# A change to a kernel

A Trainium2 kernel in raw Bass. Each change is traced through the code before it is run; then its result is given, and at the end why.

## The inputs

From the reference program:

~~~python
kernel_name = 'mk_gnn_preln_d2_gnn_r64_59b6d0'
~~~

The reference program's inputs, by name, type and shape:

~~~text
x: float32 [100000, 64]
src: int32 [50000]
dst: int32 [50000]
edge_attr_32: float32 [50000, 32]
L0_gnn_u: float32 [16, 1]
L0_gnn_W1: float32 [97, 128]
L0_gnn_b1: float32 [128]
L0_gnn_W2: float32 [128, 64]
L0_gnn_b2: float32 [64]
L1_gnn_W: float32 [64, 64]
L1_gnn_b: float32 [64]
~~~

## The kernel

This version passes the check below. Parts that the changes do not touch are left out, as marked.

~~~python
from contextlib import ExitStack
import concourse.bass as bass
from concourse import mybir
F32 = mybir.dt.float32
I32 = mybir.dt.int32
U32 = mybir.dt.uint32
BF16 = mybir.dt.bfloat16
F16 = mybir.dt.float16
ALU = mybir.AluOpType
ACT = mybir.ActivationFunctionType
AX = mybir.AxisListType
P = 128
N = 100000
E = 50000
FE = 32
D = 64
HID = 128
EPS = 1e-5
COLS = 512
POS = P * COLS
BT = 4
BLK = BT * P
BLOCKS = -(-E // BLK)
PAIRS = BLOCKS // 2
STEP = 1024
# ... lines 26 to 35 stand in the diff
PAD = GROUPS * UNIT
DUMMY = STEP
ROWS = BLOCKS * STEP + DUMMY
# ... lines 39 to 44 left out
XRING = 8
HRING = 2
# ... lines 47 to 57 stand in the diff
    T = nc.dram_tensor("node_table", [ROWS, D], F32).ap()
    rows_src = nc.dram_tensor("rows_src", [3, POS], F32).ap()
    rows_dst = nc.dram_tensor("rows_dst", [1, POS], F32).ap()
    recs = [nc.dram_tensor(f"records{s}", [(BLOCKS + 1) * BLK, REC], F32).ap() for s in range(2)]
    with ExitStack() as ctx:
        def sb(name, shape, dt=F32):
            return ctx.enter_context(nc.sbuf_tensor(name, shape, dt))
        def ps(name, shape):
            return ctx.enter_context(nc.psum_tensor(name, shape, F32))
        def sem(name):
            return ctx.enter_context(nc.semaphore(name))
        def several(name, k):
            return [sem(f"{name}_{b_}") for b_ in range(k)]
        def two(name):
            return several(name, 2)
        ident = sb("ident", [P, P])
        one = sb("one", [P, P])
        one_b = sb("one_b", [P, P], BF16)
# ... lines 76 to 80 left out
        prow_i = sb("prow_i", [P, P], I32)
        flip = sb("flip", [P, 7, P])
        psign_i = sb("psign_i", [P, 1], I32)
# ... lines 84 to 92 stand in the diff
        limit_i = sb("limit_i", [1, GROUPS], I32)
        limit = sb("limit", [1, GROUPS])
# ... lines 95 to 99 left out
        w2_s = sb("w2_s", [P, D])
        b2_bc = sb("b2_bc", [P, D])
        w_s = sb("w_s", [D, 2 * D])
        b_bc = sb("b_bc", [P, D])
        wb_s = sb("wb_s", [D + 1, D])
        wd = sb("wd", [P, 2, D])
# ... lines 106 to 113 stand in the diff
        c_bc = sb("c_bc", [P, D])
        relub = sb("relub", [P, D])
        node_i = sb("node_i", [P, COLS], I32)
# ... lines 117 to 129 left out
        side_in = sb("side_in", [P, 2])
        row_f = sb("row_f", [1, P])
# ... lines 132 to 139 stand in the diff
        gi = [sb(f"gi{s}", [P, COLS], I32) for s in range(2)]
        share = sb("share", [P, COLS])
        sx = sb("sx", [P, COLS], I32)
# ... lines 143 to 145 left out
        bound = sb("bound", [P, SPAN])
        bound_u = sb("bound_u", [P, SPAN])
# ... lines 148 to 154 stand in the diff
        start_row = [sb(f"start_row{s}", [1, GROUPS], I32) for s in range(2)]
        start_f = sb("start_f", [1, GROUPS])
# ... lines 157 to 160 left out
        source_i = sb("source_i", [P, BT], I32)
        stage_i = sb("stage_i", [P, BT], I32)
        c_rows = [sb(f"c_rows{b_}", [96, 2 * BLK]) for b_ in range(2)]
# ... lines 164 to 174 stand in the diff
        mv = [sb(f"mv{b_}", [P, BT, 2]) for b_ in range(2)]
        sd = [sb(f"sd{b_}", [P, BT]) for b_ in range(2)]
        rstd = [sb(f"rstd{b_}", [P, BT]) for b_ in range(2)]
        nmr = [sb(f"nmr{b_}", [P, BT]) for b_ in range(2)]
# ... lines 179 to 185 stand in the diff
        p_m = [ps(f"p_m{b_}", [P, BLK]) for b_ in range(2)]
        p_t = ps("p_t", [P, COLS])
        p_u = ps("p_u", [P, COLS])
# ... lines 189 to 194 stand in the diff
        s_v = sem("vector_step")
        s_src = sem("src_loaded")
# ... lines 197 to 207 left out
        s_base = sem("starts_summed")
# ... lines 209 to 223 left out
        pool_blocks = sem("pool_blocks")
        pe_blocks = sem("pe_blocks")
# ... lines 226 to 237 stand in the diff
        d_in = [two(f"dense_in{s}") for s in range(2)]
        d_out = [several(f"dense_out{s}", ORING) for s in range(2)]
        stat_ok, var_ok, sd_ok, rstd_ok = sem("stat_ok"), sem("var_ok"), sem("sd_ok"), sem("rstd_ok")
        norm_ok, h_ok, ht_ok, hts_ok = sem("norm_ok"), sem("h_ok"), sem("ht_ok"), sem("hts_ok")
        g_dense_in, g_dense_ok, g_dense_out = two("g_dense_in"), two("g_dense_ok"), two("g_dense_out")
        g_row_in, g_row_ok, g_sent = two("g_row_in"), two("g_row_ok"), two("g_sent")
# ... lines 244 to 250 stand in the diff
        for k in range(10, 17):
            turn_from.append(moves % 2)
# ... lines 253 to 257 left out
        block = ctx.enter_context(nc.Block())
        def as_row(c):
# ... lines 260 to 274 stand in the diff
                return at.rearrange("(b p t) d -> p b (t d)", b=2, p=P)
            return at.rearrange("(s p) d -> p s d", p=P)
        def looped_rows(table, m):
            return table[bass.ds(STEP * m, STEP), :].rearrange("(q p t) d -> p q (t d)", p=P, t=2)
        def buf_rows(tile, b_=0):
            return tile[:, b_, :].rearrange("p (q r) -> p q r", q=4)
        def pair_rows(tile, side):
            if side == 0:
# ... lines 283 to 289 stand in the diff
            sp.wait_ge(s_pad, 1)
            full = HALF_E // COLS
# ... lines 292 to 296 left out
            for to, of in ((0, 0), (1, 2), (2, 1)):
                sp.dma_start(w1_s[FE * to:FE * (to + 1), :], W1[FE * of:FE * (of + 1), :]).then_inc(s_w, 16)
# ... lines 299 to 301 left out
            sp.dma_start(w2_s[:, :], W2).then_inc(s_w, 16)
# ... lines 303 to 305 left out
            sp.dma_start(b_bc[:, :], b.partition_broadcast(P)).then_inc(s_w, 16)
# ... lines 307 to 315 left out
            for s in range(2):
                sp.dma_start(recs[s][BLOCKS * BLK:, :].rearrange("(p t) r -> p (t r)", t=BT), pad_rec[:, 0:BT * REC]).then_inc(s_tail, 16)
            for t in (T, out):
                sp.dma_start(t[BLOCKS * STEP:ROWS, :].rearrange("(p c) d -> p (c d)", p=P), pad_rec[:, :]).then_inc(s_tail, 16)
# ... lines 320 to 326 left out
            def windows(side, m):
                g = BLOCKS * side + m
                starts = start_row[side][0:1, PER * m:PER * (m + 1) if side == 0 else PER * m + PER // 2]
                _, at = nc.values_load_multi_w_load_instructions(starts, engines=[mybir.EngineType.SP], min_val=0, max_val=E,
# ... lines 331 to 353 left out
            for k in range(2):
                for r in range(3):
                    sp.dma_start(c_rows[k][FE * r:FE * (r + 1), :],
                                 rows_src[r, 2 * BLK * k:2 * BLK * (k + 1)].partition_broadcast(FE)).then_inc(rows_in[k], 16)
            for n in range(BLOCKS + SRC_PUT + 2):
                if n == SRC_WIN:
                    sp.wait_ge(s_preset, WRING)
# ... lines 361 to 368 left out
            for b_ in range(ORING):
                sp.wait_ge(d_out[0][b_], 16 * ((PAIRS - 1 - b_) // ORING + 1))
            sp.sem_inc(table_ok, 1)
            sp.wait_ge(s_fast, 1)
            with sp.If(sp.value_load(fast[0:1, 0:1], min_val=0, max_val=1)):
# ... lines 374 to 380 left out
                for b_ in range(ORING):
                    sp.wait_ge(d_out[1][b_], 16 * ((PAIRS - 1 - b_) // ORING + 1))
            with sp.Else():
                def dense(side, table, to):
                    def step(n):
# ... lines 386 to 392 left out
                        sp.dma_start(looped_rows(to, n), buf_rows(dout[0])).then_inc(g_dense_out[side], 16)
                        sp.wait_ge(g_dense_out[side], 16 * (n + 1))
                        sp.sem_inc(sp_steps, 1)
                    with nc.sync.Fori(0, BLOCKS - 1) as n:
                        step(n)
# ... lines 398 to 408 stand in the diff
                    sp.wait_ge(rec_out[slot], 16 * ((BLOCKS - 1 - slot) // RRING + 1))
# ... lines 410 to 422 left out
                with nc.sync.Fori(0, BLOCKS) as n:
                    sp.dma_start(c_rows[0][0:D, 0:BLK], rows_dst[0, bass.ds(BLK * n, BLK)].partition_broadcast(D)).then_inc(g_c, 16)
                    sp.wait_ge(g_rec, n + 1)
                    sp.dma_start(recs[1][bass.ds(BLK * n, BLK), 0:D].rearrange("(p t) d -> p t d", t=BT), whole[:, :, :]).then_inc(g_stored, 16)
# ... lines 427 to 430 left out
        def _(pool):
            g = nc.gpsimd
            step = [0]
            def link(ins):
                step[0] += 1
                ins.then_inc(s_pool, 1)
                pool.wait_ge(s_pool, step[0])
# ... lines 438 to 440 left out
            for m in range(7):
                g.iota(flip[:, m, :].bitcast(I32), [[2 ** (6 - m), P]], base=64, channel_multiplier=0).then_inc(s_flip, 1)
            pool.wait_ge(s_flip, 7)
            link(g.memset(dn_i[:, :], PAD))
            g.memset(ds_i[:, :], 0).then_inc(s_dpad, 1)
# ... lines 446 to 475 left out
            g.tensor_copy(ds_f[:, :], ds_i[:, :]).then_inc(s_dplane, 1)
# ... lines 477 to 480 left out
            pool.wait_ge(s_signs, SPAN)
            link(g.tensor_scalar(less[:, 1:SPAN + 1], signs[:, :], 0.5, COLS / 2, ALU.mult, ALU.add))
            g.tensor_tensor(in_group[:, :], less[:, 1:SPAN + 1], less[:, 0:SPAN], ALU.subtract).then_inc(s_above, 1)
# ... lines 484 to 489 left out
            link(g.tensor_tensor(over[:, 0:LAST], start_f[:, 1:LAST + 1], start_f[:, 0:LAST], ALU.subtract))
# ... lines 491 to 504 stand in the diff
                    pool.wait_ge(turned, n - XRING + 1)
                for t in range(BT):
                    g.indirect_dma_start(
                        out=xa[n % XRING][:, t, 0:FE], out_offset=None, in_=edge_attr,
                        in_offset=bass.IndirectOffsetOnAxis(ap=gi[0][:, BT * n + t:BT * n + t + 1], axis=0)).then_inc(gathered[n % XRING], 16)
            def gather_x(n):
                k = BLOCKS + n
                if n < XRING:
                    pool.wait_ge(turned, k - XRING + 1)
                else:
                    pool.wait_ge(h_ok, n - XRING + 1)
                for t in range(BT):
                    g.indirect_dma_start(
                        out=xa[k % XRING][:, t, :], out_offset=None, in_=T,
                        in_offset=bass.IndirectOffsetOnAxis(ap=gi[1][:, BT * n + t:BT * n + t + 1], axis=0)).then_inc(gathered[k % XRING], 16)
# ... lines 520 to 525 stand in the diff
                pool.wait_ge(table_ok, 1)
                for n in range(BLOCKS):
                    gather_x(n)
            with pool.Else():
                def scatter(side, table):
                    with g.Fori(0, BLOCKS) as n:
                        pool.wait_ge(g_row_ok[side], n + 1)
                        pool.sem_inc(pool_blocks, 1)
                        for t in range(BT):
                            g.indirect_dma_start(
                                out=table, out_offset=bass.IndirectOffsetOnAxis(ap=stage_i[:, t:t + 1], axis=0),
                                in_=whole[:, t, :], in_offset=None, compute_op=ALU.add).then_inc(g_sent[side], 16)
                    pool.wait_ge(g_sent[side], 16 * BT * BLOCKS)
                scatter(0, T)
                with g.Fori(0, BLOCKS) as n:
                    pool.wait_ge(g_edge, n + 1)
                    pool.sem_inc(pool_blocks, 1)
                    for t in range(BT):
                        g.indirect_dma_start(
                            out=source_i[:, t:t + 1], out_offset=None, in_=src.rearrange("(e a) -> e a", a=1),
                            in_offset=bass.IndirectOffsetOnAxis(ap=stage_i[:, t:t + 1], axis=0)).then_inc(g_source, 16)
                    pool.wait_ge(g_source, 16 * BT * (n + 1))
                    pool.sem_inc(pool_blocks, 1)
                    for t in range(BT):
                        g.indirect_dma_start(
                            out=xa[0][:, t, :], out_offset=None, in_=T,
                            in_offset=bass.IndirectOffsetOnAxis(ap=source_i[:, t:t + 1], axis=0)).then_inc(g_x, 16)
                scatter(1, out)
        @block.scalar
        def _(act):
# ... lines 556 to 572 left out
            act.wait_ge(s_base, 1)
# ... lines 574 to 577 left out
            def scale_attr(n):
                act.wait_ge(gathered[n % XRING], 16 * BT * (n // XRING + 1))
# ... lines 580 to 583 left out
            def upper_windows(m):
                g = BLOCKS + m
                starts = start_row[1][0:1, PER * m + PER // 2:PER * (m + 1)]
                _, at = nc.values_load_multi_w_load_instructions(starts, engines=[mybir.EngineType.Activation], min_val=0, max_val=E,
                                                                 skip_runtime_bounds_check_because="each start is a count of rows, lowered to its limit on the chip")
                for n in range(AHEAD + 1) if m == 0 else [min(m + AHEAD, BLOCKS - 1)]:
                    stored = BLOCKS + n
                    act.wait_ge(rec_out[stored % RRING], 16 * (stored // RRING + 1))
                act.wait_ge(expanded, g - WRING + 1)
                for q in range(PER // 2):
                    s.dma_start(win[g % WRING][0:WP, PER // 2 + q, :], recs[1][bass.ds(at[q], WP), :]).then_inc(win_in[g % WRING], 16)
            def load_rows(k):
                act.wait_ge(feats_ok, 2 * k - 2)
                for r in range(3):
                    s.dma_start(c_rows[k % 2][FE * r:FE * (r + 1), :],
                                rows_src[r, 2 * BLK * k:2 * BLK * (k + 1)].partition_broadcast(FE)).then_inc(rows_in[k % 2], 16)
            def hidden(n):
                act.wait_ge(z_ok, n + 1)
                if n >= 2:
# ... lines 603 to 622 stand in the diff
            act.wait_ge(s_pt[0], 15)
# ... lines 624 to 635 left out
            for n in range(BLOCKS + SRC_REC):
# ... lines 637 to 642 left out
                if n == 3:
                    act.wait_ge(s_base, 2)
                    for h, row in enumerate(p_s[0]):
# ... lines 646 to 655 stand in the diff
                s.activation(sd[n % 2][:, :], mv[n % 2][:, :, 1], ACT.Sqrt, bias=eps_t[:, :]).then_inc(sd_ok, 1)
# ... lines 657 to 665 left out
            def take_turned(n):
# ... lines 667 to 669 left out
                s.copy(agg[n % 2][:, :], p_g[n % 2][:, 0:2 * P]).then_inc(hts_ok, 1)
            act.wait_ge(s_fast, 1)
            with act.If(act.value_load(fast[0:1, 0:1], min_val=0, max_val=1)):
                for n in range(BLOCKS + DST_WIN):
                    if valid(n - 1):
                        normalize(n - 1)
                    if valid(n):
# ... lines 677 to 687 stand in the diff
            with act.Else():
# ... lines 689 to 697 left out
        def _(dve):
            step = [0]
            v = nc.vector
            def link(ins):
                step[0] += 1
                ins.then_inc(s_v, 1)
                dve.wait_ge(s_v, step[0])
# ... lines 705 to 715 left out
            def row_of_empty():
                dve.wait_ge(s_w, 192)
                link(v.scalar_tensor_tensor(bias_z[:, :], w1u[:, :], u_s[:, 0:1], b1_s[:, :], ALU.mult, ALU.add))
                v.tensor_scalar(r0[:, :], bias_z[:, :].to_broadcast([P, P]), 0.0, None, ALU.max).then_inc(s_r0, 1)
# ... lines 720 to 732 left out
            def three_parts(row, at):
                link(v.tensor_copy(part_b[0][:, :], row[:, :]))
                link(v.tensor_tensor(part_f[0][:, :], row[:, :], part_b[0][:, :], ALU.subtract))
                link(v.tensor_copy(part_b[1][:, :], part_f[0][:, :]))
                link(v.tensor_tensor(part_f[1][:, :], part_f[0][:, :], part_b[1][:, :], ALU.subtract))
                link(v.tensor_scalar(part_f[1][:, :], part_f[1][:, :], ident[:, at + 2:at + 3], None, ALU.mult))
                link(v.scalar_tensor_tensor(part_f[2][:, :], part_b[1][:, :], ident[:, at + 1:at + 2], part_f[1][:, :], ALU.mult, ALU.add))
                link(v.scalar_tensor_tensor(part_f[1][:, :], part_b[0][:, :], ident[:, at + 0:at + 1], part_f[2][:, :], ALU.mult, ALU.add))
# ... lines 741 to 754 stand in the diff
                link(v.tensor_copy(low_node[:, :], low_node_i[:, 0:1]))
                link(v.tensor_scalar(bound_u[:, :], span_f[:, :], low_node[:, 0:1], None, ALU.add))
                v.tensor_scalar(bound[:, :], bound_u[:, :], float(UNIT), UNIT / 2 - 0.5, ALU.mult, ALU.add).then_inc(s_bound, 1)
            def rows_above():
                for k in range(SPAN):
                    v.tensor_scalar(above[:, k, :], group_of[:, :], bound_u[:, k:k + 1], None, ALU.is_gt)
                dve.wait_ge(s_signs, SPAN * 2)
                link(v.tensor_scalar(less[:, 1:SPAN + 1], signs[:, :], 0.5, COLS / 2, ALU.mult, ALU.add))
                v.tensor_tensor(in_group[:, :], less[:, 1:SPAN + 1], less[:, 0:SPAN], ALU.subtract).then_inc(s_above, 1)
# ... lines 764 to 771 left out
            def beside_turn(t):
# ... lines 773 to 788 left out
                elif t == 7:
                    weights_turned()
# ... lines 791 to 799 stand in the diff
                    dve.wait_ge(s_rows1, 1)
                    v.reduce_sum(wrong[0:1, 1:2], over[:, 0:LAST], AX.X)
# ... lines 802 to 820 left out
            def sort(to_turn, turned_by, beside=lambda t: None):
# ... lines 822 to 839 left out
                def exchange_halves(d, of=None, half_of=None, last=False, turned_next=False):
# ... lines 841 to 848 left out
                    first, _ = pairs(first_b, d)
                    apart, _ = pairs(apart_b, d)
# ... lines 851 to 907 left out
            def prepare(side, ka, kb):
# ... lines 909 to 925 left out
                if side == 0:
# ... lines 927 to 932 left out
                    v.tensor_scalar(hb[:, :], ha[:, :], -1.0, 1.0, ALU.mult, ALU.add).then_inc(s_row, 1)
# ... lines 934 to 952 left out
            def scans(n):
# ... lines 954 to 961 left out
                first = carry[:, 0:1] if n == 0 else feats[(n - 1) % 2][:, BLK - 1:BLK]
                v.tensor_tensor_scan(f[0:64, :], c[0:64, at:at + BLK], p_g[n % 2][0:64, :], first[0:64],
# ... lines 964 to 1006 stand in the diff
                if b_ == 0:
# ... lines 1008 to 1010 left out
                to = p_e[side][m % len(p_e[side])]
                if side == 0:
                    ins = v.tensor_tensor(dout[pair_ % ORING][:, b_, :], to[:, :], din[pair_ % 2][:, b_, :], ALU.add)
# ... lines 1014 to 1019 stand in the diff
                if valid(n - SRC_ADD):
# ... lines 1021 to 1032 stand in the diff
                    group_starts()
                    v.reduce_sum(wrong1[:, :], wrong[:, :], AX.X).then_inc(s_wrong, 1)
                if n == 5:
                    dve.wait_ge(s_wsum, 1)
                    v.tensor_scalar(fast[:, :], p_u[0:1, COLS - 1:COLS], 0.0, None, ALU.is_equal).then_inc(s_fast, 1)
# ... lines 1038 to 1040 left out
            with dve.If(dve.value_load(fast[0:1, 0:1], min_val=0, max_val=1)):
                def moments(n):
                    k = BLOCKS + n
                    dve.wait_ge(gathered[k % XRING], 16 * BT * (k // XRING + 1))
# ... lines 1045 to 1051 left out
                def norm(n):
# ... lines 1053 to 1057 left out
                    v.scalar_tensor_tensor(nmr[n % 2][:, :], mv[n % 2][:, :, 0], -1.0, rstd[n % 2][:, :],
                                           ALU.mult, ALU.mult).then_inc(norm_ok, 1)
                for n in range(BLOCKS + DST_ADD):
                    if valid(n):
# ... lines 1062 to 1073 stand in the diff
                        add_dense(1, n - DST_ADD)
            with dve.Else():
                step[0] = links
                dve.wait_ge(s_col, 2)
                def dense(side, row):
                    def step(n, parts=1):
                        dve.wait_ge(g_dense_in[side], 16 * (n + parts))
                        v.tensor_tensor(dout[0][:, 0, :].rearrange("p (q d) -> p q d", d=D),
                                        din[0][:, 0, :].rearrange("p (q d) -> p q d", d=D),
                                        row[:, :].unsqueeze(1).to_broadcast([P, 2 * BT, D]), ALU.add).then_inc(g_dense_ok[side], 1)
# ... lines 1084 to 1086 left out
                        step(n)
                    step(BLOCKS - 1, parts=2 if side == 0 else 1)
# ... lines 1089 to 1100 stand in the diff
                permute(sx, 3, 7)
                dense(0, c_bc)
# ... lines 1103 to 1113 left out
                with v.Fori(0, BLOCKS) as n:
                    v.tensor_copy(stage_i[:, :], gi[1][:, bass.ds(BT * n, BT)]).then_inc(g_edge, 1)
# ... lines 1116 to 1127 left out
                    v.scalar_tensor_tensor(nmr[0][:, :], mv[0][:, :, 0], -1.0, rstd[0][:, :], ALU.mult, ALU.mult).then_inc(g_norm, 1)
# ... lines 1129 to 1131 left out
                    v.tensor_tensor_scan(gagg[0:D, :], c_rows[0][0:D, 0:BLK], p_g[0][0:D, :], carry[0:D, 0:1],
                                         ALU.mult, ALU.add).then_inc(g_agg, 1)
                    dve.wait_ge(g_agg, n + 1)
                    v.tensor_copy(carry[0:D, :], gagg[0:D, BLK - 1:BLK]).then_inc(g_carry, 1)
                    dve.wait_ge(g_y, n + 1)
                    v.scalar_tensor_tensor(whole[:, :, :], p_m[0][:, 0:BT * D].rearrange("p (t d) -> p t d", d=D), 0.0,
                                           relub[:, :].unsqueeze(1).to_broadcast([P, BT, D]),
                                           ALU.max, ALU.subtract).then_inc(g_rec, 1)
# ... lines 1140 to 1145 left out
        def _(pe):
            mm = nc.tensor.matmul
# ... lines 1148 to 1174 left out
            turn_columns(p_z[1], dn_f).then_inc(s_dturn, 1)
            def between_turns(t):
                if t == 7:
                    sum_starts(1, 1)
                elif t == 5:
                    pe.wait_ge(s_r0, 1)
                    mm(p_g[0][:, 0:D], r0[:, :], w2_s[:, :], start=True, stop=True)
                    tr(p_g[1][:, 0:D], w_s[:, :], ident[0:D, 0:D]).then_inc(s_pw, 1)
            def index_turns(side):
# ... lines 1184 to 1187 left out
                mm(p_u[:, 259:260], shifted[:, 2:P + 2], side_out[:, 1:2], start=True, stop=True).then_inc(s_pt[side], 1)
# ... lines 1189 to 1191 left out
            tr(p_u[0:1, 0:P], rowmax[:, :], ident[:, :]).then_inc(s_pt[0], 1)
            pe.wait_ge(s_tt[0], 18)
            mm(p_u[:, 256:257], pmax[0:1, 0:P], one[0:1, 0:1], start=True, stop=True).then_inc(s_pt[0], 1)
# ... lines 1195 to 1212 left out
            def layer1(n):
                if n >= 2:
                    pe.wait_ge(hid_ok, n - 1)
                    keep_busy(p_z[n % 2])
                pe.wait_ge(feats_ok, n + 1)
                mm(p_z[n % 2][:, :], w1_s[:, :], feats[n % 2][:, :], start=True, stop=True).then_inc(z_ok, 1)
# ... lines 1219 to 1225 stand in the diff
                last.then_inc(m_ok, 1)
            def expand(side, m):
                k = BLOCKS * side + m
                ring = p_e[side]
                to = ring[m % len(ring)]
                if side == 1 or m >= 2:
                    pe.wait_ge(added, max(k - len(ring) + 1, BLOCKS * side))
                    if side == 0:
                        keep_busy(to)
# ... lines 1235 to 1252 stand in the diff
                if valid(n + 1):
                    turn_attr(n + 1)
                if n == 2:
                    sum_starts(0, 2)
                if n == 5:
                    pe.wait_ge(s_wrong, 1)
                    mm(p_u[0:1, COLS - 1:COLS], wrong1[:, 0:1], one[:, 0:1], start=True, stop=True).then_inc(s_wsum, 1)
# ... lines 1260 to 1266 left out
            with pe.If(pe.value_load(fast[0:1, 0:1], min_val=0, max_val=1)):
                def turn_h(n):
# ... lines 1269 to 1271 left out
                    for h in range(2):
                        last = tr(p_g[n % 2][:, P * h:P * (h + 1)], hn[n % 2][:, 2 * h:2 * h + 2, :].rearrange("p t d -> p (t d)"), ident[:, :])
                    last.then_inc(ht_ok, 1)
# ... lines 1275 to 1281 stand in the diff
                    last.then_inc(m_ok, 1)
                for n in range(BLOCKS + DST_EXP):
                    if valid(n - DST_EXP):
                        expand(1, n - DST_EXP)
# ... lines 1286 to 1322 left out
~~~

## The check

Each version is built for the chip and then run in the instruction-level simulator with its race detector on. The run must end, and the outputs must be finite and agree with the reference within bounds. A version can fail by a data race, a semaphore race, a deadlock, NaN or inf, wrong values, a read of memory that it has not written, or a refusal by the build. The simulator fills memory that was never written with NaN and refuses most reads of bytes that still belong to an earlier tile.

## Change 1, to the kernel above

~~~diff
--- before.py
+++ after.py
@@ -26,10 +26,10 @@
 UNIT = 128
 PER = 8
 WP = 112
-CONST = (125, 122)
+CONST = (126, 127)
 AHEAD = 2
-REC = 98
-KEY = 96
+REC = 66
+KEY = 64
 GROUPS = 800
 SPAN = 12
 LAST = BLOCKS * PER
@@ -47,11 +47,12 @@
 RRING = 4
 WRING = 4
 ORING = 3
-SRC_REC, SRC_WIN, SRC_HOT, SRC_EXP, SRC_ADD, SRC_PUT = 2, 5, 7, 8, 9, 11
-DST_TAKE, DST_CONV, DST_UP, DST_REC, DST_WIN, DST_HOT, DST_EXP, DST_ADD, DST_PUT = 2, 3, 4, 5, 9, 11, 12, 13, 15
+SRC_REC, SRC_WIN, SRC_HOT, SRC_EXP, SRC_ADD, SRC_PUT = 1, 4, 6, 7, 8, 10
+DST_TAKE, DST_CONV, DST_REC, DST_WIN, DST_HOT, DST_EXP, DST_ADD, DST_PUT = 2, 3, 4, 8, 10, 11, 12, 14
 assert BLOCKS % 2 == 0 and N <= BLOCKS * STEP and PAD % STEP == 0
 assert HALF_E < 2 ** LOW and LOW_TOP < 255 * 256 and PAD + HIGH_ADD < 2 ** 17
 assert BT * REC <= DUMMY // P * D
+assert HRING * STEP <= SPAN * GROUPS // 2
 def valid(n):
     return 0 <= n < BLOCKS
 def build(nc, x, src, dst, edge_attr, u, W1, b1, W2, b2, W, b, out):
@@ -84,9 +85,9 @@
         psign = sb("psign", [P, 1])
         eps_t = sb("eps_t", [P, 1])
         shifted = sb("shifted", [P, P + 2])
-        node_i16 = sb("node_i16", [P, 2 * UNIT], I32)
         node_of = sb("node_of", [P, 2 * UNIT], BF16)
         base_i = sb("base_i", [P, GROUPS], I32)
+        node_i16 = base_i[:, 0:2 * UNIT]
         base_f = sb("base_f", [P, GROUPS])
         group_of = sb("group_of", [P, GROUPS], F16)
         span_f = sb("span_f", [P, SPAN])
@@ -106,8 +107,7 @@
         bias_z = sb("bias_z", [P, 1])
         r0 = sb("r0", [P, P])
         c_neg = sb("c_neg", [P, D])
-        c3 = [sb(f"c3_{s}", [P, D], BF16) for s in range(2)]
-        mask = [sb(f"mask{s}", [P, 1]) for s in range(2)]
+        added_rows = sb("added_rows", [P, D])
         nc3 = sb("nc3", [P, BT, D], BF16)
         part_b = [sb(f"part_b{q}", [P, D], BF16) for q in range(2)]
         part_f = [sb(f"part_f{q}", [P, D]) for q in range(3)]
@@ -132,8 +132,6 @@
         rowmax = sb("rowmax", [P, 1])
         pmax = sb("pmax", [1, P + 1])
         carry_p = sb("carry_p", [P, 1])
-        dn_i = sb("dn_i", [P, COLS], I32)
-        ds_i = sb("ds_i", [P, COLS], I32)
         dn_f = sb("dn_f", [P, COLS])
         ds_f = sb("ds_f", [P, COLS])
         pair = sb("pair", [P, 2], I32)
@@ -148,7 +146,9 @@
         signs = sb("signs", [P, SPAN])
         less = sb("less", [P, SPAN + 1])
         in_group = sb("in_group", [P, SPAN], F16)
-        above = sb("above", [P, SPAN, GROUPS], F16)
+        shared = sb("shared", [P, SPAN * GROUPS], F16)
+        above = shared[:, :].rearrange("p (k g) -> p k g", g=GROUPS)
+        shared_f = shared[:, :].bitcast(F32)
         sign_out = sb("sign_out", [P, COLS])
         over = sb("over", [1, GROUPS])
         over2 = sb("over2", [1, GROUPS])
@@ -164,11 +164,12 @@
         feats = [sb(f"feats{b_}", [96, BLK]) for b_ in range(2)]
         carry = sb("carry", [96, 1])
         hid = [sb(f"hid{b_}", [P, BLK]) for b_ in range(2)]
+        dn_i, ds_i = hid[0][:, :].bitcast(I32), hid[1][:, :].bitcast(I32)
         rec = [sb(f"rec{b_}", [P, BT, REC]) for b_ in range(RRING)]
         win = [sb(f"win{b_}", [P, 8, REC]) for b_ in range(WRING)]
-        rest = [sb(f"rest{b_}", [P, BT, D]) for b_ in range(2)]
-        rel = [sb(f"rel{b_}", [P, 8, 2], BF16) for b_ in range(2)]
-        oneh = [[sb(f"oneh{s}_{b_}", [P, *shape, UNIT], BF16) for b_ in range(HRING)] for s, shape in enumerate(((PER // 2, 3), (PER,)))]
+        rel = [sb(f"rel{b_}", [P, PER]) for b_ in range(2)]
+        hot0 = [sb(f"oneh{b_}", [P, PER // 2, 3, UNIT]) for b_ in range(HRING)]
+        hot1 = [shared_f[:, STEP * b_:STEP * (b_ + 1)].rearrange("p (s n) -> p s n", n=UNIT) for b_ in range(HRING)]
         din = [sb(f"din{b_}", [P, 2, BLK]) for b_ in range(2)]
         dout = [sb(f"dout{b_}", [P, 2, BLK]) for b_ in range(ORING)]
         stat = [sb(f"stat{b_}", [P, BT, 6]) for b_ in range(2)]
@@ -179,7 +180,6 @@
         hn = [sb(f"hn{b_}", [P, BT, D]) for b_ in range(2)]
         agg = [sb(f"agg{b_}", [P, 2 * P]) for b_ in range(2)]
         whole = sb("whole", [P, BT, D])
-        part = sb("part", [P, BT, D])
         gagg = sb("gagg", [D + 1, BLK])
         p_g = [ps(f"p_g{b_}", [P, BLK]) for b_ in range(2)]
         p_z = [ps(f"p_z{b_}", [P, BLK]) for b_ in range(2)]
@@ -189,6 +189,7 @@
         p_e = [[p_t, p_u], [p_t, p_u, p_z[1]]]
         p_d = [p_m, [p_m[0], p_m[1], p_z[0]]]
         p_s = [(p_t, p_u), p_m]
+        nodes = p_m[0][:, BT * D:BT * D + 2 * UNIT]
         s_w = sem("weights_loaded")
         s_const = sem("constants_made")
         s_pool = sem("pool_step")
@@ -226,12 +227,13 @@
         sp_steps = sem("sp_steps")
         s_r0 = sem("r0_ready")
         s_preset = sem("windows_preset")
+        s_preset1 = sem("dst_onehots_preset")
         s_start = sem("src_starts_ready")
         gathered = several("gathered", XRING)
         rows_in = two("rows_in")
         scaled, turned, scanned, feats_ok = sem("scaled"), sem("turned"), sem("scanned"), sem("feats_ok")
         z_ok, hid_ok, m_ok = sem("z_ok"), sem("hid_ok"), sem("m_ok")
-        upper_ok, rest_ok, middle_ok, lower_ok = sem("upper_ok"), sem("rest_ok"), sem("middle_ok"), sem("lower_ok")
+        copied = sem("records_copied")
         rec_out = several("rec_out", RRING)
         win_in = several("win_in", WRING)
         rel_ok, hot_ok, expanded, added = sem("rel_ok"), sem("hot_ok"), sem("expanded"), sem("added")
@@ -244,7 +246,6 @@
         g_pad, g_dst_in, g_rows_stored = sem("g_pad"), sem("g_dst_in"), sem("g_rows_stored")
         g_edge, g_source, g_x = sem("g_edge"), sem("g_source"), sem("g_x")
         g_stat, g_var, g_sd, g_rstd = sem("g_stat"), sem("g_var"), sem("g_sd"), sem("g_rstd")
-        g_part = sem("g_part")
         g_norm, g_h, g_ht, g_c = sem("g_norm"), sem("g_h"), sem("g_ht"), sem("g_c")
         g_agg, g_carry, g_y, g_rec, g_stored = sem("g_agg"), sem("g_carry"), sem("g_y"), sem("g_rec"), sem("g_stored")
         turn_from, moves = [], 9 * 10 // 2
@@ -260,15 +261,11 @@
             return c.rearrange("(a n) -> a n", a=1)
         def as_rows(c):
             return c.rearrange("(p j) -> p j", j=COLS)
-        def words(tile):
-            return tile[:, :, :].rearrange("p s w -> p (s w)").bitcast(BF16).rearrange("p (s w) -> p s w", w=2 * REC)
         def win_count(k):
             return sum(16 * PER // (2 if j < BLOCKS else 1) for j in range(k % WRING, k + 1, WRING))
         def delta(k):
             side, n = divmod(k, BLOCKS)
             return p_d[side][n % len(p_d[side])][:, 0:BT * D].rearrange("p (t d) -> p t d", d=D)
-        high_half = [t[:, :, :].rearrange("p t d -> p (t d)").bitcast(BF16).rearrange("p (t d w) -> p t d w", t=BT, w=2)[:, :, :, 1] for t in rest]
-        rec_words, win_words = [words(t) for t in rec], [words(t) for t in win]
         def rows_of(table, side, k):
             at = table[STEP * 2 * k:STEP * (2 * k + 2), :]
             if side == 0:
@@ -283,7 +280,7 @@
                 return tile[:, :, :]
             return tile[:, :, :].rearrange("p b (s d) -> p (b s) d", d=D)
         left = N - (BLOCKS - 1) * STEP - 512
-        def rec_rows(side, n, width=REC):
+        def rec_rows(side, n):
             return recs[side][BLK * n:BLK * (n + 1), :].rearrange("(p t) r -> p (t r)", t=BT)
         @block.sync
         def _(sp):
@@ -398,11 +395,7 @@
                     step(BLOCKS - 1)
                 def load_records(side):
                     with nc.sync.Fori(0, BLOCKS) as n:
-                        if side == 0:
-                            sp.dma_start(rec[0][:, :, :].rearrange("p t r -> p (t r)"),
-                                         recs[side][bass.ds(BLK * n, BLK), :].rearrange("(p t) r -> p (t r)", t=BT)).then_inc(g_row_in[side], 16)
-                        else:
-                            sp.dma_start(rec[0][:, :, 0:D], recs[side][bass.ds(BLK * n, BLK), 0:D].rearrange("(p t) d -> p t d", t=BT)).then_inc(g_row_in[side], 16)
+                        sp.dma_start(rec[0][:, :, 0:D], recs[side][bass.ds(BLK * n, BLK), 0:D].rearrange("(p t) d -> p t d", t=BT)).then_inc(g_row_in[side], 16)
                         sp.wait_ge(g_sent[side], 16 * BT * (n + 1))
                         sp.sem_inc(sp_steps, 1)
                 for slot in range(RRING):
@@ -491,14 +484,12 @@
             link(g.tensor_scalar(over[:, 0:LAST], over[:, 0:LAST], float(WP), None, ALU.is_gt))
             g.tensor_tensor(over[:, 0:LAST], over[:, 0:LAST], over2[:, 0:LAST], ALU.add).then_inc(s_rows1, 1)
             pool.wait_ge(s_wts, 1)
-            for t in oneh[0]:
+            for t in hot0:
                 link(g.memset(t[96:P, :, :, :], 0.0))
-                link(g.tensor_copy(t[96:P, :, 0:2, :], mask[0][96:P, 0:1].unsqueeze(2).unsqueeze(3).to_broadcast([P - 96, PER // 2, 2, UNIT])))
-            for t in oneh[1]:
-                link(g.tensor_copy(t[96:P, :, :], mask[1][96:P, 0:1].unsqueeze(2).to_broadcast([P - 96, PER, UNIT])))
-            for r, (t, w) in enumerate(zip(win, win_words)):
+                link(g.tensor_copy(t[96:P, :, 0:2, :], ident[96:P, CONST[0]:CONST[0] + 1].unsqueeze(2).unsqueeze(3).to_broadcast([P - 96, PER // 2, 2, UNIT])))
+            for r, t in enumerate(win):
                 link(g.memset(t[96:P, :, :], 0.0))
-                g.tensor_copy(w[96:P, :, 0:D], c3[1][96:P, :].unsqueeze(1).to_broadcast([P - 96, 8, D])).then_inc(s_preset, 1)
+                g.tensor_copy(t[96:P, :, 0:D], added_rows[96:P, :].unsqueeze(1).to_broadcast([P - 96, PER, D])).then_inc(s_preset, 1)
                 pool.wait_ge(s_preset, r + 1)
             def gather_attr(n):
                 if n >= XRING:
@@ -520,6 +511,12 @@
             pool.wait_ge(s_gi, 1)
             for n in range(BLOCKS):
                 gather_attr(n)
+            for b_ in range(XRING):
+                pool.wait_ge(gathered[b_], 16 * BT * len(range(b_, BLOCKS, XRING)))
+            pool.wait_ge(s_base, 2)
+            for r, t in enumerate(hot1):
+                g.tensor_copy(t[96:P, :, :], ident[96:P, CONST[1]:CONST[1] + 1].unsqueeze(2).to_broadcast([P - 96, PER, UNIT])).then_inc(s_preset1, 1)
+                pool.wait_ge(s_preset1, r + 1)
             pool.wait_ge(s_fast, 1)
             with pool.If(pool.value_load(fast[0:1, 0:1], min_val=0, max_val=1)):
                 pool.wait_ge(s_dcols, 1)
@@ -603,20 +600,16 @@
                     act.wait_ge(m_ok, n - 1)
                 s.activation(hid[n % 2][:, :].rearrange("p (t n) -> p n t", n=P), p_z[n % 2][:, :].rearrange("p (n t) -> p n t", t=BT),
                              ACT.Relu, bias=bias_z[:, :]).then_inc(hid_ok, 1)
-            def upper(k):
+            def record(side, n):
+                k = BLOCKS * side + n
                 act.wait_ge(m_ok, k + 1)
                 if k >= RRING:
                     act.wait_ge(rec_out[k % RRING], 16 * (k // RRING))
-                s.copy(rec_words[k % RRING][:, :, 0:D], delta(k)).then_inc(upper_ok, 1)
-            def middle(side, n):
-                k = BLOCKS * side + n
-                act.wait_ge(rest_ok, k + 1)
                 s.copy(rec[k % RRING][:, :, KEY], rn[side][:, BT * n:BT * (n + 1)])
-                s.copy(rec_words[k % RRING][:, :, D:2 * D], high_half[k % 2]).then_inc(middle_ok, 1)
+                s.copy(rec[k % RRING][:, :, 0:D], delta(k)).then_inc(copied, 1)
             def store_rec(side, n):
                 k = BLOCKS * side + n
-                act.wait_ge(middle_ok, k + 1)
-                act.wait_ge(lower_ok, k + 1)
+                act.wait_ge(copied, k + 1)
                 s.dma_start(rec_rows(side, n), rec[k % RRING][:, :, :].rearrange("p t r -> p (t r)")).then_inc(rec_out[k % RRING], 16)
             def from_columns(to, of):
                 return s.copy(to[:, :].rearrange("c (n t) -> c t n", t=BT), of[:, :].rearrange("c (t n) -> c t n", n=P))
@@ -646,10 +639,7 @@
                         last = s.copy(start_f[:, 400 * h:400 * (h + 1)], row[0:1, 0:400])
                     last.then_inc(s_near, 1)
                 if valid(n - SRC_REC):
-                    middle(0, n - SRC_REC)
-                if valid(n - 1):
-                    upper(n - 1)
-                if valid(n - SRC_REC):
+                    record(0, n - SRC_REC)
                     store_rec(0, n - SRC_REC)
             def deviation(n):
                 act.wait_ge(var_ok, n + 1)
@@ -677,11 +667,8 @@
                         deviation(n)
                     if valid(n - DST_TAKE):
                         take_turned(n - DST_TAKE)
-                    if valid(n - DST_UP):
-                        upper(BLOCKS + n - DST_UP)
                     if valid(n - DST_REC):
-                        middle(1, n - DST_REC)
-                    if valid(n - DST_REC):
+                        record(1, n - DST_REC)
                         store_rec(1, n - DST_REC)
                     if valid(n - DST_WIN):
                         upper_windows(n - DST_WIN)
@@ -741,14 +728,9 @@
             def constant_c():
                 three_parts(c_neg, 0)
                 link(v.tensor_copy(nc3[:, :, :], part_f[1][:, :].unsqueeze(1).to_broadcast([P, BT, D])))
-            def constant_b2():
-                three_parts(c_bc, CONST[0])
-                link(v.tensor_copy(c3[0][:, :], part_f[1][:, :]))
-            def constant_b():
-                three_parts(b_bc, CONST[1])
-                link(v.tensor_tensor(c3[1][:, :], part_f[1][:, :], c3[0][:, :], ALU.add))
-                for s in range(2):
-                    link(v.reduce_sum(mask[s][:, :], ident[:, CONST[s]:CONST[s] + 3], AX.X))
+            def constant_rows():
+                link(v.tensor_scalar(part_f[1][:, :], c_bc[:, :], ident[:, CONST[0]:CONST[0] + 1], None, ALU.mult))
+                link(v.scalar_tensor_tensor(added_rows[:, :], b_bc[:, :], ident[:, CONST[1]:CONST[1] + 1], part_f[1][:, :], ALU.mult, ALU.add))
                 v.tensor_copy(rowmax[:, :], eps_t[:, :]).then_inc(s_wts, 1)
             def bounds(first_node_i):
                 link(v.tensor_scalar(low_node_i[:, 0:1], first_node_i, 7, None, ALU.logical_shift_right))
@@ -791,9 +773,7 @@
                 elif t == 8:
                     constant_c()
                 elif t == 9:
-                    constant_b2()
-                elif t == 10:
-                    constant_b()
+                    constant_rows()
                 elif t == 11:
                     positions()
                 elif t == 13:
@@ -964,43 +944,34 @@
                                      ALU.mult, ALU.add)
                 v.tensor_tensor_scan(f[64:96, :], c[64:96, at:at + BLK], p_g[n % 2][0:32, :], first[64:96],
                                      ALU.min, ALU.max).then_inc(feats_ok, 1)
-            def remainder(k):
-                dve.wait_ge(upper_ok, k + 1)
-                if k >= 2:
-                    dve.wait_ge(middle_ok, k - 1)
-                v.tensor_tensor(rest[k % 2][:, :, :], delta(k), rec_words[k % RRING][:, :, 0:D], ALU.subtract).then_inc(rest_ok, 1)
-            def lower(k):
-                dve.wait_ge(rest_ok, k + 1)
-                v.tensor_tensor(rec_words[k % RRING][:, :, 2 * D:3 * D], rest[k % 2][:, :, :], high_half[k % 2], ALU.subtract).then_inc(lower_ok, 1)
             def relative(side, m):
                 k = BLOCKS * side + m
                 dve.wait_ge(win_in[k % WRING], win_count(k))
-                if side == 1:
-                    v.tensor_tensor(rel[k % 2][0:WP, :, :], win[k % WRING][0:WP, :, KEY].unsqueeze(2).to_broadcast([WP, PER, 2]),
-                                    base_f[0:WP, PER * m:PER * (m + 1)].unsqueeze(2).to_broadcast([WP, PER, 2]), ALU.subtract).then_inc(rel_ok, 1)
-                    return
-                v.tensor_tensor(rel[k % 2][0:WP, :, :].rearrange("p (q a) i -> p q a i", a=2),
-                                win[k % WRING][0:WP, :, KEY].rearrange("p (q a) -> p q a", a=2).unsqueeze(3).to_broadcast([WP, PER // 2, 2, 2]),
-                                base_f[0:WP, PER * m:PER * (m + 1):2].unsqueeze(2).unsqueeze(3).to_broadcast([WP, PER // 2, 2, 2]),
-                                ALU.subtract).then_inc(rel_ok, 1)
+                if side == 0:
+                    v.tensor_tensor(rel[k % 2][0:WP, :].rearrange("p (q a) -> p q a", a=2),
+                                    win[k % WRING][0:WP, :, KEY].rearrange("p (q a) -> p q a", a=2),
+                                    base_f[0:WP, PER * m:PER * (m + 1):2].unsqueeze(2).to_broadcast([WP, PER // 2, 2]),
+                                    ALU.subtract).then_inc(rel_ok, 1)
+                else:
+                    v.tensor_tensor(rel[k % 2][0:WP, :], win[k % WRING][0:WP, :, KEY], base_f[0:WP, PER * m:PER * (m + 1)],
+                                    ALU.subtract).then_inc(rel_ok, 1)
             def onehots(side, m):
                 k = BLOCKS * side + m
                 if m >= HRING:
                     dve.wait_ge(expanded, k - HRING + 1)
+                elif side == 1:
+                    dve.wait_ge(s_preset1, HRING)
                 dve.wait_ge(rel_ok, k + 1)
-                hot, near = oneh[side][m % HRING], rel[k % 2][0:WP, :, :].rearrange("p (q a) i -> p q a i", a=2)
-                nodes, loads = node_of[0:WP, :].rearrange("p (n i) -> p n i", i=2), PER // 2
+                near = rel[k % 2][0:WP, :]
                 if side == 1:
-                    v.tensor_tensor(hot[0:WP, :, :].rearrange("p s (n i) -> p s n i", i=2),
-                                    nodes[:, 0:UNIT // 2, :].unsqueeze(1).to_broadcast([WP, PER, UNIT // 2, 2]),
-                                    rel[k % 2][0:WP, :, :].unsqueeze(2).to_broadcast([WP, PER, UNIT // 2, 2]), ALU.is_equal).then_inc(hot_ok, 1)
+                    v.tensor_tensor(hot1[m % HRING][0:WP, :, :], nodes[0:WP, 0:UNIT].unsqueeze(1).to_broadcast([WP, PER, UNIT]),
+                                    near.unsqueeze(2).to_broadcast([WP, PER, UNIT]), ALU.is_equal).then_inc(hot_ok, 1)
                     return
-                v.tensor_tensor(hot[0:WP, :, 0:2, :].rearrange("p q s (n i) -> p q (s n) i", i=2),
-                                nodes.unsqueeze(1).to_broadcast([WP, loads, UNIT, 2]),
-                                near[:, :, 0, :].unsqueeze(2).to_broadcast([WP, loads, UNIT, 2]), ALU.is_equal)
-                v.tensor_tensor(hot[0:WP, :, 2, :].rearrange("p q (n i) -> p q n i", i=2),
-                                nodes[:, UNIT // 2:UNIT, :].unsqueeze(1).to_broadcast([WP, loads, UNIT // 2, 2]),
-                                near[:, :, 1, :].unsqueeze(2).to_broadcast([WP, loads, UNIT // 2, 2]), ALU.is_equal).then_inc(hot_ok, 1)
+                hot, near = hot0[m % HRING], near.rearrange("p (q a) -> p q a", a=2)
+                v.tensor_tensor(hot[0:WP, :, 0:2, :].rearrange("p q s n -> p q (s n)"), nodes[0:WP, :].unsqueeze(1).to_broadcast([WP, PER // 2, 2 * UNIT]),
+                                near[:, :, 0].unsqueeze(2).to_broadcast([WP, PER // 2, 2 * UNIT]), ALU.is_equal)
+                v.tensor_tensor(hot[0:WP, :, 2, :], nodes[0:WP, UNIT:2 * UNIT].unsqueeze(1).to_broadcast([WP, PER // 2, UNIT]),
+                                near[:, :, 1].unsqueeze(2).to_broadcast([WP, PER // 2, UNIT]), ALU.is_equal).then_inc(hot_ok, 1)
             def add_dense(side, m):
                 k, pair_, b_ = BLOCKS * side + m, m // 2, m % 2
                 dve.wait_ge(expanded, k + 1)
@@ -1014,6 +985,7 @@
                 else:
                     ins = v.scalar_tensor_tensor(dout[pair_ % ORING][:, b_, :], to[:, :], 0.0, din[pair_ % 2][:, b_, :], ALU.max, ALU.add)
                 ins.then_inc(added, 1)
+            link(v.tensor_copy(nodes, node_of[:, :]))
             for n in range(BLOCKS + SRC_ADD):
                 if valid(n):
                     scans(n)
@@ -1021,12 +993,7 @@
                     add_dense(0, n - SRC_ADD)
                 if valid(n - SRC_HOT):
                     relative(0, n - SRC_HOT)
-                if valid(n - SRC_REC):
-                    remainder(n - SRC_REC)
-                if valid(n - SRC_HOT):
                     onehots(0, n - SRC_HOT)
-                if valid(n - SRC_REC):
-                    lower(n - SRC_REC)
                 if n == 1:
                     rows_above()
                 if n == 3:
@@ -1062,12 +1029,8 @@
                         moments(n)
                     if valid(n - DST_HOT):
                         relative(1, n - DST_HOT)
-                    if valid(n - DST_REC):
-                        remainder(BLOCKS + n - DST_REC)
                     if valid(n):
                         norm(n)
-                    if valid(n - DST_REC):
-                        lower(BLOCKS + n - DST_REC)
                     if valid(n - DST_HOT):
                         onehots(1, n - DST_HOT)
                     if valid(n - DST_ADD):
@@ -1089,12 +1052,7 @@
                 def stage_rows(side):
                     with v.Fori(0, BLOCKS) as n:
                         dve.wait_ge(g_row_in[side], 16 * (n + 1))
-                        if side == 0:
-                            v.tensor_tensor(part[:, :, :], rec_words[0][:, :, 0:D], rec_words[0][:, :, D:2 * D], ALU.add).then_inc(g_part, 1)
-                            dve.wait_ge(g_part, n + 1)
-                            v.tensor_tensor(whole[:, :, :], part[:, :, :], rec_words[0][:, :, 2 * D:3 * D], ALU.add)
-                        else:
-                            v.tensor_copy(whole[:, :, :], rec[0][:, :, 0:D])
+                        v.tensor_copy(whole[:, :, :], rec[0][:, :, 0:D])
                         v.tensor_copy(stage_i[:, :], sx[:, bass.ds(BT * n, BT)]).then_inc(g_row_ok[side], 1)
                         dve.wait_ge(g_sent[side], 16 * BT * (n + 1))
                         v.tensor_copy(rowmax[:, :], eps_t[:, :])
@@ -1219,7 +1177,7 @@
             def layer2(n):
                 pe.wait_ge(hid_ok, n + 1)
                 if n >= 2:
-                    pe.wait_ge(rest_ok, n - 1)
+                    pe.wait_ge(copied, n - 1)
                 mm(p_m[n % 2][:, 0:BT * D], one_b[0:3, :], nc3[0:3, :, :].rearrange("p q d -> p (q d)"), start=True, stop=False)
                 for t in range(BT):
                     last = mm(p_m[n % 2][:, D * t:D * (t + 1)], hid[n % 2][:, P * t:P * (t + 1)], w2_s[:, :], start=False, stop=t == BT - 1)
@@ -1235,18 +1193,14 @@
                 pe.wait_ge(hot_ok, k + 1)
                 if side == 1:
                     for s in range(PER):
-                        for w in range(3):
-                            last = mm(to[:, D * s:D * (s + 1)], oneh[1][m % HRING][:, s, :], win_words[k % WRING][:, s, D * w:D * (w + 1)],
-                                      start=w == 0, stop=w == 2)
+                        last = mm(to[:, D * s:D * (s + 1)], hot1[m % HRING][:, s, :], win[k % WRING][:, s, 0:D], start=True, stop=True)
                     last.then_inc(expanded, 1)
                     return
                 for q in range(PER // 2):
                     for t, parts in enumerate((((0, 0),), ((1, 0), (2, 1)))):
                         for j, (s, a) in enumerate(parts):
-                            for w in range(3):
-                                last = mm(to[:, (2 * q + t) * D:(2 * q + t + 1) * D], oneh[side][m % HRING][:, q, s, :],
-                                          win_words[k % WRING][:, 2 * q + a, D * w:D * (w + 1)],
-                                          start=j == 0 and w == 0, stop=j == len(parts) - 1 and w == 2)
+                            last = mm(to[:, (2 * q + t) * D:(2 * q + t + 1) * D], hot0[m % HRING][:, q, s, :], win[k % WRING][:, 2 * q + a, 0:D],
+                                      start=j == 0, stop=j == len(parts) - 1)
                 last.then_inc(expanded, 1)
             turn_attr(0)
             for n in range(BLOCKS + SRC_EXP):
@@ -1275,7 +1229,7 @@
                 def conv(n):
                     k = BLOCKS + n
                     pe.wait_ge(hts_ok, n + 1)
-                    pe.wait_ge(rest_ok, max(k - 2, BLOCKS))
+                    pe.wait_ge(copied, max(k - 2, BLOCKS))
                     for h in range(2):
                         last = mm(p_d[1][n % 3][:, P * h:P * (h + 1)], agg[n % 2][:, P * h:P * (h + 1)], wd[:, :, :].rearrange("p t d -> p (t d)"),
                                   start=True, stop=True)
~~~

### Trace

1. Hunks in order.
- Constants: CONST (126, 127), REC 66, KEY 64, every SRC/DST distance shortened by one, DST_UP gone, new assert on the size of `shared`.
- SBUF names: `node_i16` becomes a view of `base_i`; `c3`/`mask` become `added_rows`; `dn_i`/`ds_i` become views of `hid`; `above` becomes a view of `shared`; `rest` and `part` go; `rel`, `hot0` and `hot1` become fp32, with `hot1` over `shared`.
- PSUM: `nodes = p_m[0][:, 256:512]`.
- Semaphores: `s_preset1` and `copied` arrive; `upper_ok`, `rest_ok`, `middle_ok`, `lower_ok` and `g_part` go.
- SP: the slow path loads D columns for both sides.
- Pool: presets from `ident` and `added_rows`; waits for all attribute gathers and `s_base` 2, then presets `hot1`.
- Activation: one `record` replaces `upper` and `middle`.
- Vector: `constant_rows`, fp32 `relative`/`onehots`, a copy into `nodes` before the loop, a plain `whole` copy.
- PE: single fp32 products in `expand`; `layer2` and `conv` wait on `copied`.

2. Space. Per partition, `hot0` takes 2*4*3*128*4 = 12288 bytes against 6144. Removed are 4096 (old `oneh[1]`), 4096 (`dn_i`, `ds_i`), 2048 (`rest`), 4096 (`win`), 2048 (`rec`), 1024 (`part`) and 1024 (`node_i16`). The total shrinks. `hot1` needs 2*1024 floats and `shared_f` has 4800. No space refusal follows.

3. Do the constant rows still add correctly? `added_rows` holds `c_bc` in row 126 and `b_bc` in row 127. `hot0` slots 0 and 1 are `ident[:, 126]` in rows 96 to 127, so one only in row 126; slot 2 is zeroed. `hot1` is one only in row 127. Side 0 therefore adds c once per output group and side 1 adds b once. Vector rewrites rows 0 to 111 only, and window rows 112 to 125 are zero in the D columns that `expand` reads, because `added_rows`, copied there after the memset, is zero in those rows. Values agree. `s_wts` follows the linked write of `added_rows`, so the Pool read is ordered.

4. Record ring. With BLOCKS = 98, `record(0, 0)` waits `m_ok` 1, copies KEY and D columns, and raises `copied` to 1; the store waits for 1. `layer2(2)` waits `copied` 1, so p_m[0] has been read. At n = 50 `layer2` waits 49, which `record(0, 48)` supplies in Activation iteration 49. The last record of side 0 gives 98. `conv(0)` waits max(96, 98) = 98; `conv(3)` waits 99, given by `record(1, 0)` in iteration 4. Does iteration 4 need `conv(3)` first? `record(1, 0)` needs only `m_ok` 99, from `conv(0)`. There is no cycle here.

5. `hot1` over `above`. PE reads `above` for the start sums, and Activation reads the summed rows after `act.wait_ge(s_base, 2)`. Pool waits the same count before writing rows 96 to 127. Vector's `onehots(1, 0)` and `(1, 1)` wait `s_preset1` 2; from m = 2 they wait `expanded`. The sum that raises `s_base` is left out, but the name and Activation's wait put it after PE's reads. Pool's own wait is fed by PE at n == 2, whose inputs do not need Pool past that point in any printed line, so no deadlock shows.

6. `dn_i`/`ds_i` under `hid`. `hidden(0)` waits `z_ok` 1, long after the index planes are converted: `ds_f` is copied from `ds_i` on Pool before Pool raises `s_rows1`, which Vector waits for before its main loop. The `dn_i` reader is in left-out lines. The `base_i`/`node_i16` alias also rests on left-out lines; neither is guessed at.

7. Earlier distances. `expand(0, 1)` writes p_u at PE n = 8, with no wait on `added`. Could it overwrite the `fast` cell p_u[0:1, 511] before Vector reads it at n == 5? It needs `hot_ok` 2, raised by Vector at n = 7, after that read. Closed by `pe.wait_ge(hot_ok, k + 1)`.

8. `rel`: `relative` raises `rel_ok` and `onehots` waits k + 1 before reading. Keys and node numbers are small integers, so fp32 equality is exact.

9. `nodes` data. p_m[0] columns 256 to 511 are written by `link(v.tensor_copy(nodes, node_of[:, :]))`, a 4-byte PSUM write. `p_s[1]` also uses p_m[0][0:1, 0:400]. Is Activation's read of that row ordered before the copy? Pool forms `over` from `start_f` and raises `s_rows1`; Vector waits `s_rows1` 1 beside the turns, before the loop. Ordered. Does `start=True` in `layer2` destroy the columns? The Trainium skill's PSUM page says such a matmul clears bits over the bank and not the data, so bytes 1024 to 2047 keep the node numbers. `conv` writes columns 0 to 255 only.

10. `nodes` accesses against PE. `layer2(n)` with n even writes p_m[0][:, 0:256] over all four quadrants, guarded by `hid_ok` n + 1 and `copied` n - 1. Vector's `onehots(0, n - 6)` reads p_m[0][0:112, 256:512], guarded by `expanded` and `rel_ok`. Take n = 6: Vector runs `scans(6)` and raises `feats_ok` 7, then does `relative(0, 0)` and `onehots(0, 0)`, whose operations cover 4*256 and 4*128 elements. Meanwhile PE may still have `layer2(4)` into p_m[0] to run, after Activation's `hidden(4)`. No wait ties `layer2(4)` to `hot_ok` 1, nor `onehots(0, 0)` to `m_ok` 5. For these two both orders, and an overlap, are possible. The same holds at n = 50 for `layer2(48)` and `onehots(0, 44)`.

11. Activation as well: `record(0, 6)` reads p_m[0][:, 0:256] at its iteration 7, after `m_ok` 7, while Vector reads `nodes` for `onehots(0, 1)`. Nothing orders these two either. On side 1, `conv(n)` with n % 3 == 0 writes p_m[0] while `onehots(1, n - 10)` reads it.

12. Do disjoint columns save it? The PSUM page states that any two of these engines on one bank and one 32-partition quadrant at once raise a collision, disjoint columns and two reads included, and that the hardware does not arbitrate. Here the quadrants overlap fully over partitions 0 to 111. Before the change Vector touched p_m in `remainder` only, after `upper_ok`, and `layer2` waited `rest_ok`, so the bank was handed over by semaphores. Those waits are gone, and `copied` covers Activation's read alone.

13. Weighing. Values, record ring, presets and distances hold on the printed lines. The one place left open is the bank of p_m[0], now read by Vector in the one-hots without an order against PE's writes or Activation's reads, on both sides. No bytes overlap, so a detector that goes by bytes alone would let it through, and that keeps a pass possible. The forecast is an unordered PSUM bank access, first met around block 6 of the source side.

Verdict before the run: it fails with a data race (chance of passing: 42 in 100).

### Result

The version failed with a data race.

~~~text
PsumBankConflict: PSUM bank conflict (core 0): DVE READ(p_m0) and the earlier Activation READ(p_m0) both use PSUM bank 4, partitions 0-31, and nothing orders them: the earlier instruction is Activation instruction #91 and engine DVE is only synchronized with Activation instructions through #81.
Prior Instruction I-10461 : ACT TensorCopy out=[dt.float32@rec0_set:[[264, 128], [66, 4], [1, 64]]] in=[dt.float32@p_m0_set:[[512, 128], [1, 256]]]  update:S[records_copied]++1
Current Instruction I-17440 : DVE TensorTensor wait:S[rel_ok]>=1 out=[dt.float32@oneh0_set:[[1536, 112], [384, 4], [1, 256]]] in=[dt.float32@p_m0_set+256:[[512, 112], [0, 4], [1, 256]], dt.float32@rel0_set:[[8, 112], [2, 4], [0, 256]]] op=AluOpType.is_equal 
~~~

## Trying a fix

Steps 10 to 12 found it; step 11 names the read pair. The Activation copy is #91, a `record` read of p_m0 columns 0 to 255 into rec0; Vector, synchronized only through #81, reads `nodes` at p_m0+256 for `onehots(0, 0)`. The node numbers must leave PSUM, whose eight banks are all used.

~~~diff
--- before.py
+++ after.py
@@ -190,5 +190,5 @@
         p_d = [p_m, [p_m[0], p_m[1], p_z[0]]]
         p_s = [(p_t, p_u), p_m]
-        nodes = p_m[0][:, BT * D:BT * D + 2 * UNIT]
+        nodes = node_of[:, :]
         s_w = sem("weights_loaded")
         s_const = sem("constants_made")
@@ -986,5 +986,4 @@
                     ins = v.scalar_tensor_tensor(dout[pair_ % ORING][:, b_, :], to[:, :], 0.0, din[pair_ % 2][:, b_, :], ALU.max, ALU.add)
                 ins.then_inc(added, 1)
-            link(v.tensor_copy(nodes, node_of[:, :]))
             for n in range(BLOCKS + SRC_ADD):
                 if valid(n):
~~~

The one-hots on both sides now read `node_of` in SBUF, so Vector no longer touches p_m[0] there, and no space is added. The numbers are the same ones the PSUM copy held; a BF16 input beside an fp32 one was already used by the old `remainder`. The main risk is a second fault hidden behind the first, in the `hot1` overlay, the aliases of `hid`, or the destination distances, none of which this run had reached in full. Chance of passing: 77 in 100.

The patched version passed the check.

The pass bears out the diagnosis: with `nodes` read from `node_of` in SBUF, the check reported no conflict and no second fault showed; the patched version was not run on a chip. The patch cures the fault with no added wait and gives up the fp32 PSUM copy. "must leave PSUM" is too strong: semaphore order would do. "none of which this run had reached in full" is false of `hid`: `hidden(0)` and `hidden(1)` had overwritten both aliases.

## Why change 1 failed

The case turns on the rule of the Trainium skill's PSUM page that two engines on one bank and quadrant need an order, reads included. Before the change the one-hots read `node_of` in SBUF, so of Vector's reads only `remainder` needed the handover on this path. A chip would be harmed when the reads overlap: the page reports the collision error and wrong data for colliding readers.

The trace in hindsight. The cause was reached. Step 12 decided it, on the two-bank-user rule; step 11 named the engines and kind of access, with blocks 6 and 1 where the message has `onehots(0, 0)` and likely `record(0, 4)`.

False steps:
- Step 1, "every SRC/DST distance shortened by one": `DST_TAKE` stays 2 and `DST_CONV` stays 3; the others shrink by one.
- Step 10, `onehots(0, n - 6)` "guarded by `expanded`": at n = 6 that wait is skipped, since it needs `m >= HRING`.
- Step 11, `conv(n)` beside `onehots(1, n - 10)`: this mixes block and iteration numbers. By `DST_CONV` 3 and `DST_HOT` 10, the iteration of `conv(n)` is that of `onehots(1, n - 7)`.
- Step 4, "needs only `m_ok` 99": `record(1, 0)` has k = 98 and also waits `rec_out[2]` 16 * 24 = 384.
- Step 12, "Vector touched p_m in `remainder` only": the slow path also reads `p_m[0]` into `whole`.

Step 13's doubt about a byte-only detector is settled by the failing run. Steps 5, 6 and 9 rested partly on left-out lines. The patched version passed with the parts that steps 5 and 6 treat in place, but it has no copy into `nodes`, so its pass does not test step 9.

To carry over. When a constant table moves into spare columns of a PSUM bank, list every engine that touches that bank and require an order between the accesses of any two engines that share a 32-partition quadrant of it, reads against reads included, however disjoint the columns.
